# A change to a kernel

A Trainium2 kernel in raw Bass. Each change is traced through the code before it is run; then its result is given, and at the end why.

## The inputs

From the reference program:

~~~python
kernel_name = 'mk_perceiver_d4_seqx_r8_d1c990'
~~~

The reference program's inputs, by name, type and shape:

~~~text
x: float32 [1, 64, 256]
ctx_2048: float32 [1, 6272, 256]
mask_BxS2_ff1: float32 [1, 6272]
mask_BxSx4224_bf0: bool [1, 64, 528]
L0_xattn_Wq: float32 [256, 256]
L0_xattn_bq: float32 [256]
L0_xattn_Wk: float32 [256, 256]
L0_xattn_bk: float32 [256]
L0_xattn_Wv: float32 [256, 256]
L0_xattn_bv: float32 [256]
L0_xattn_Wqf: float32 [64, 16]
L0_xattn_Wkf: float32 [64, 16]
L0_xattn_Wo: float32 [256, 256]
L0_xattn_bo: float32 [256]
L0_attn_Wqkv: float32 [256, 768]
L0_attn_bqkv: float32 [768]
L0_attn_Wo: float32 [256, 256]
L0_attn_bo: float32 [256]
L0_ffn_router_weight: float32 [8, 256]
L0_ffn_sh_gate: float32 [1024, 256]
L0_ffn_sh_up: float32 [1024, 256]
L0_ffn_sh_down: float32 [256, 1024]
L0_ffn_r_gate: float32 [128, 256]
L0_ffn_r_up: float32 [128, 256]
L0_ffn_r_down: float32 [256, 128]
L1_xattn_Wq: float32 [256, 256]
L1_xattn_bq: float32 [256]
L1_xattn_Wkv: float32 [256, 512]
L1_xattn_bkv: float32 [512]
L1_xattn_Wp: float32 [256, 256]
L1_xattn_bp: float32 [256]
L1_attn_w_qkv: float32 [256, 768]
L1_attn_b_qkv: float32 [768]
L1_attn_w_out: float32 [256, 256]
L1_attn_b_out: float32 [256]
L1_ffn_gate_weight: float32 [8, 256]
L1_ffn_gate_lora_A: float32 [16, 256]
L1_ffn_gate_lora_B: float32 [8, 16]
L1_ffn_gate_up_proj: float32 [8, 256, 256]
L1_ffn_down_proj: float32 [8, 128, 256]
L1_ffn_gup_lora_A: float32 [8, 16, 256]
L1_ffn_gup_lora_B: float32 [8, 256, 16]
L1_ffn_down_lora_A: float32 [8, 16, 128]
L1_ffn_down_lora_B: float32 [8, 256, 16]
L2_xattn_ln_w: float32 [256]
L2_xattn_ln_b: float32 [256]
L2_xattn_wq: float32 [2048, 256]
L2_xattn_wq_scale: float32 []
L2_xattn_q_in_scale: float32 [256]
L2_xattn_wqx: float32 [2048, 256]
L2_xattn_wqx_scale: float32 []
L2_xattn_qx_in_scale: float32 [256]
L2_xattn_wk: float32 [1024, 256]
L2_xattn_wk_scale: float32 []
L2_xattn_k_in_scale: float32 [256]
L2_xattn_wv: float32 [1024, 256]
L2_xattn_wv_scale: float32 []
L2_xattn_v_in_scale: float32 [256]
L2_xattn_w_kv_x: float32 [2048, 256]
L2_xattn_qln_w: float32 [128]
L2_xattn_qln_b: float32 [128]
L2_xattn_kln_w: float32 [128]
L2_xattn_kln_b: float32 [128]
L2_xattn_qxln_w: float32 [128]
L2_xattn_qxln_b: float32 [128]
L2_xattn_kxln_w: float32 [128]
L2_xattn_kxln_b: float32 [128]
L2_xattn_wproj: float32 [256, 4096]
L2_xattn_proj_w_scale: float32 []
L2_xattn_proj_in_scale: float32 []
L2_xattn_proj_smooth: float32 [4096]
L2_attn_Wq: float32 [256, 256]
L2_attn_bq: float32 [256]
L2_attn_Wk: float32 [64, 256]
L2_attn_bk: float32 [64]
L2_attn_Wv: float32 [64, 256]
L2_attn_bv: float32 [64]
L2_attn_Wo: float32 [256, 256]
L2_attn_bo: float32 [256]
L2_ffn_ln1_w: float32 [256]
L2_ffn_ln2_w: float32 [256]
L2_ffn_Wq: float32 [256, 256]
L2_ffn_Wk: float32 [256, 256]
L2_ffn_Wv: float32 [256, 256]
L2_ffn_Wo: float32 [256, 256]
L2_ffn_A: float32 [256, 16]
L2_ffn_B: float32 [16, 1024]
L2_ffn_W_in_base: float32 [1024, 256]
L2_ffn_W_up_base: float32 [1024, 256]
L2_ffn_W_down: float32 [256, 1024]
L3_xattn_wq: float32 [256, 256]
L3_xattn_wk: float32 [256, 256]
L3_xattn_wv: float32 [256, 256]
L3_xattn_wo: float32 [256, 256]
L3_attn_Wq: float32 [256, 256]
L3_attn_bq: float32 [256]
L3_attn_Wk: float32 [256, 256]
L3_attn_bk: float32 [256]
L3_attn_Wv: float32 [256, 256]
L3_attn_bv: float32 [256]
L3_attn_convq_w: float32 [256, 1, 3]
L3_attn_convq_b: float32 [256]
L3_attn_convk_w: float32 [256, 1, 3]
L3_attn_convk_b: float32 [256]
L3_attn_ssm_kernel: float32 [256, 256]
L3_attn_D_skip: float32 [256]
L3_attn_Wo: float32 [256, 256]
L3_attn_bo: float32 [256]
L3_ffn_shared_w1: float32 [2, 256, 176]
L3_ffn_shared_b1: float32 [2, 176]
L3_ffn_shared_w2: float32 [2, 176, 256]
L3_ffn_shared_b2: float32 [2, 256]
L3_ffn_routed_w1: float32 [16, 256, 176]
L3_ffn_routed_b1: float32 [16, 176]
L3_ffn_routed_w2: float32 [16, 176, 256]
L3_ffn_routed_b2: float32 [16, 256]
L3_ffn_centroids: float32 [16, 256]
L3_ffn_bias: float32 [16]
~~~

## The kernel

This version passes the check below. Parts that the changes do not touch are left out, as marked.

~~~python
from contextlib import ExitStack
import numpy as np
import concourse.bass as bass
from concourse import mybir
ALU = mybir.AluOpType
ACT = mybir.ActivationFunctionType
AX = mybir.AxisListType.X
F32 = mybir.dt.float32
BF16 = mybir.dt.bfloat16
U32 = mybir.dt.uint32
T = 64
D = 256
KT = D // 128
# ... lines 14 to 29 left out
PAIRS = NH // 2
# ... lines 31 to 33 left out
NQ = 2 * GROUPS
NE = 18
FF = 176
FH = FF // 2
# ... lines 38 to 50 left out
def k_major(m):
    k, n = m.shape
    return m.reshape(k // 128, 128, n).transpose(1, 0, 2).reshape(128, -1)
def rows(m):
    out = np.zeros((128, m.shape[1]), np.float32)
    out[:m.shape[0]] = m
    return out
# ... lines 58 to 63 left out
def expert_columns(a):
    e, r, i = a.shape
    out = np.zeros((i, e, e, r), np.float32)
    for n in range(e):
        out[:, n, n, :] = a[n].T
    return out.reshape(i, -1)
def column(v):
    return v.reshape(-1, 128).T
def by_head(w):
# ... lines 73 to 81 stand in the diff
    + [(2, "f0_gate", 2048), (2, "f0_up", 2048), (2, "f0_routed", 784), (2, "f0_down", 2048)]
    + [(3, "x1", 1024), (4, "a1", 2048)]
    + [(5, "f1_gate", 280), (5, "f1_lora", 1792)] + [(5, f"f1_experts{n}", 1536) for n in range(4)]
    + [(6, "x2_qx0", 2048), (6, "x2_qx1", 2048), (6, "x2_q0", 2048), (6, "x2_q1", 2048), (6, "x2_k", 2048),
       (6, "x2_v", 2048), (6, "x2_kx", 2048), (6, "x2_vx", 2048)]
    + [(6, f"x2_proj{n}", 2048) for n in range(4)]
# ... lines 88 to 94 stand in the diff
    cat = lambda *p: np.concatenate(p, 1)
    last = int(name[-1]) if name[-1].isdigit() else 0
    half = lambda n, i: k_major(np.ascontiguousarray(a[n][1024 * i:1024 * (i + 1)].T))
    if name == "pre":
        return cat(tr("L0_xattn_Wk"), k_major(cat(a["L0_xattn_Wv"].T, a["L1_xattn_Wkv"])))
# ... lines 100 to 124 left out
    if name.startswith("f1_experts"):
        two = [cat(k_major(a["L1_ffn_gate_up_proj"][e]), a["L1_ffn_down_proj"][e]) for e in (2 * last, 2 * last + 1)]
# ... lines 127 to 148 left out
    if name == "f2_gate":
        return tr("L2_ffn_W_in_base")
    if name == "f2_up":
        return tr("L2_ffn_W_up_base")
    if name == "f2_down":
        return tr("L2_ffn_W_down")
    if name == "x3":
        return cat(*(tr(f"L3_xattn_{w}") for w in ("wq", "wk", "wv", "wo")))
    if name == "a3":
# ... lines 158 to 169 stand in the diff
    r = {"bv0": a["L0_xattn_bv"], "bo0": a["L0_xattn_bo"], "a0_qkv": a["L0_attn_bqkv"], "a0_out": a["L0_attn_bo"],
         "kv1": a["L1_xattn_bkv"], "q1": a["L1_xattn_bq"], "out1": a["L1_xattn_bp"],
         "a1_qkv": by_head(a["L1_attn_b_qkv"][None])[0], "a1_out": a["L1_attn_b_out"],
         "a2_qkv": np.concatenate([a["L2_attn_bq"], for_query_groups(a["L2_attn_bk"]).ravel(),
                                   for_query_groups(a["L2_attn_bv"]).ravel()]),
         "a2_out": a["L2_attn_bo"], "a3_out": a["L3_attn_bo"], "f3_bias": a["L3_ffn_bias"]}
    qkv = [n for n, _ in ROW_BIASES if n.endswith("_qkv")]
    part = lambda n, i: r[n][D * i:D * (i + 1)]
# ... lines 178 to 189 stand in the diff
         "head_ln": np.stack([x2(n) for n in ("qln_w", "qln_b", "kln_w", "kln_b", "qxln_w", "qxln_b",
                                              "kxln_w", "kxln_b")], 1),
         "smooth": column(x2("proj_smooth")),
         "scales": np.broadcast_to(np.array([np.asarray(s).reshape(()) for s in scalars], np.float32), (128, 6)),
         "ln1_w": column(a["L2_ffn_ln1_w"]), "ln2_w": column(a["L2_ffn_ln2_w"]),
         "a3_b": np.concatenate([column(a["L3_attn_" + n]) for n in ("bq", "bk", "bv")], 1),
# ... lines 196 to 203 stand in the diff
             ("heads16", 8), ("heads8", 16), ("neg_half", 1), ("earlier8", 64), ("earlier16", 256),
             ("rope1", 8), ("rope2", 16), ("two_heads", 2), ("dft", 2 * FREQ), ("idft", 2 * T))
def rope_table(angle):
    cos, sin = np.cos(angle), np.sin(angle)
    return np.tile(np.concatenate([cos, cos, -sin, sin], 1), (2, 1))
# ... lines 209 to 228 left out
    return np.concatenate([rows(np.asarray(c[n], np.float32)) for n, _ in CONSTANTS], 1)
# ... lines 230 to 249 left out
def perceiver(nc, io, first=0, last=11):
# ... lines 251 to 255 left out
    pieces = [p for p in PIECES if runs(p[0]) or (p[0] == -1 and sweep)]
    piece_no = {n: k for k, (_, n, _) in enumerate(pieces)}
# ... lines 258 to 261 left out
    with ExitStack() as stack:
        def sb(name, shape, dt=F32):
# ... lines 264 to 271 stand in the diff
                           ("f2_attn_ready", 8, 1), ("x3_factor_ready", 9, 1), ("a3_kv_ready", 10, 1), ("a3_product_ready", 10, 1), ("a3_y_ready", 10, 1)),
# ... lines 273 to 286 left out
            "logits_psum": (("f0_logits_psum", 2, 1), ("f1_logits_psum", 5, 1), ("f3_logits_psum", 11, 1)),
# ... lines 288 to 303 stand in the diff
        }
        shared_by = {name: by for by, signals in shared.items() for name, _, _ in signals}
        def sem(name):
            name = shared_by.get(name, name)
            if name not in sems:
                sems[name] = stack.enter_context(nc.semaphore(name))
            return sems[name]
        def since(name, n):
            for other, s, times in shared[shared_by[name]]:
                if other == name:
                    return n
                if runs(s):
                    n = n + times
# ... lines 317 to 324 left out
        xnT = sb("xnT", [128, KT, 2, T])
# ... lines 326 to 332 left out
        S = sb("S", [128, SK])
# ... lines 334 to 340 left out
        ps = stack.enter_context(nc.psum_tensor("ps", [128, 8, 512], F32))
        psf = ps[:, :, :].rearrange("p b n -> p (b n)")
        def bank(b, n=512, p=128):
            return ps[0:p, b, 0:n]
        def C(name):
            a, w = constant_at[name]
            return consts[:, a:a + w]
        def V(name):
            a, w = column_at[name]
            return cols[:, a:a + w]
# ... lines 351 to 353 left out
        def scratch(a, n, p=128):
            return S[0:p, a:a + n]
        def cut(ap, *dims):
            if len(dims) == 2:
                return ap.rearrange("p (a b) -> p a b", a=dims[0])
            return ap.rearrange("p (a b c) -> p a b c", a=dims[0], b=dims[1])
        def spread(ap, axis, n):
            shape = list(ap.shape)
            return ap.unsqueeze(axis).broadcast_to(shape[:axis] + [n] + shape[axis:])
        late = [n for n, (_, name, _) in enumerate(pieces) if runs(9) and name in F3_LATE]
# ... lines 364 to 370 stand in the diff
            n = piece_no[name]
            if n in late:
                eng.wait_ge(sem("weights_late"), 16 * (late.index(n) + 1))
                return
            eng.wait_ge(sem(f"weights_in{n % NSLOT}"), 16 * (n // NSLOT + 1))
        weights_used = sem("weights_used")
        steps = {"dve": 0, "act": 0, "pool": 0}
        def link(eng, name, ins):
            steps[name] += 1
            ins.then_inc(sem(name + "_step"), 1)
            eng.wait_ge(sem(name + "_step"), steps[name])
# ... lines 382 to 405 left out
        def norm_pool(pool, n):
            k = norm_no[n]
            if k == 0:
                pool.wait_ge(sem("constants_in"), 16)
# ... lines 410 to 416 stand in the diff
            if transposed_no[n] == 0:
# ... lines 418 to 421 left out
            for k in range(KT):
                ins = pe.transpose(ps[:, 7, k * T:(k + 1) * T], src[:, k * 128:(k + 1) * 128], C("ident")[0:T, 0:T])
            ins.then_inc(sem("normT_psum"), 1)
        def norm_scalar(act, n):
            act.wait_ge(sem("normT_psum"), transposed_no[n] + 1)
            act.copy(xnT[:, :, 0, :], cut(bank(7, KT * T), KT, T)).then_inc(sem("normT_ready"), 1)
# ... lines 428 to 433 left out
        def residual_vector(dve, s, product, ready):
            dve.wait_ge(*ready)
            if s in biased:
                dve.wait_ge(sem("x_biased"), biased.index(s) + 1)
            link(dve, "dve", dve.tensor_tensor(x[:, :], x[:, :], product, ALU.add))
# ... lines 439 to 457 left out
        def out_scalar(act, s):
            k = outs.index(s)
            act.wait_ge(sem("attendedT_psum"), k + 1)
            act.copy(attendedT[:, :, :], cut(bank(7, KT * T), KT, T)).then_inc(sem("attendedT_ready"), 1)
# ... lines 462 to 486 left out
        def mha_tensor(pe, s, n, meanwhile=None):
# ... lines 488 to 492 left out
            for k in range(KT):
                of_dims = cut(w[:, 768 * k:768 * k + 768], 3, D)
                for c in range(2):
                    ins = pe.matmul(ps[rows_of(c), 0, :], xnT[:, k, 0, :], of_dims[:, c:3:2 - c, :], start=k == 0, stop=k == KT - 1,
                                    skip_group_check=True)
# ... lines 498 to 509 left out
            for c in range(2):
                pe.wait_ge(sem("mha_keys_ready"), 2 * u + c + 1)
                for half in range(2):
                    part = keys[:, half, mha_part(g, c), :].rearrange("p h t -> p (h t)")
                    ins = pe.matmul(ps[rows_of(half), m_scores_bank[c], 0:g // 2 * T], m_qT[:, half, :], part, start=not masked, stop=True,
                                    skip_group_check=True)
# ... lines 516 to 536 left out
            pe.wait_ge(sem("attended"), outs.index(s) + 1)
            pe.transpose(ps[:, 7, 0:128], m_attended, C("ident")).then_inc(sem("attendedT_psum"), 1)
            project_out(pe, s, w[:, 1536:2048], MHA[s]["piece"])
        def mha_vector(dve, s):
# ... lines 541 to 545 left out
                ins = dve.tensor_tensor(m_qkv, bank(0), R(m["bias"], 128)[:, 0:2 * D], ALU.add)
# ... lines 547 to 562 left out
            dve.tensor_copy(values[0:T, :, 0:d], v[0:T, :, 0, :]).then_inc(sem("untold"), 1)
# ... lines 564 to 566 left out
            dve.tensor_scalar(m_qT, qT, m["scale"], None, ALU.mult).then_inc(sem("untold"), 1)
# ... lines 568 to 626 left out
        def rows_of(c):
            return slice(T * c, T * c + T)
# ... lines 629 to 674 left out
            pe.wait_ge(sem("f0_hidden"), since("f0_hidden", 1))
            for m in range(4):
                pe.transpose(ps[:, 2, 128 * m:128 * m + 128], f0_act[:, 128 * m:128 * m + 128], C("ident"))
            pe.wait_ge(sem("f0_hidden"), since("f0_hidden", 2))
            pe.transpose(ps[:, 3, 0:T], f0_small, C("ident")[0:T, 0:T]).then_inc(sem("f0_hT_psum"), 1)
            pe.wait_ge(sem("f0_hT"), since("f0_hT", 1))
# ... lines 681 to 693 left out
                dve.wait_ge(sem("f0_tanh"), since("f0_tanh", part + 1))
                if part == 0:
                    dve.wait_ge(sem("f0_part_psum"), 2)
                silu_vector(dve, hidden, g, u, sem("f0_hidden"))
# ... lines 698 to 715 left out
            act.activation(f0_act, bank(0), ACT.Tanh, scale=0.5).then_inc(sem("f0_tanh"), 1)
            act.wait_ge(sem("f0_hidden_psum"), since("f0_hidden_psum", 1))
            act.activation(f0_small, ps[0:T, 4, 0:128], ACT.Tanh, scale=0.5).then_inc(sem("f0_tanh"), 1)
            narrow_values(act, 6, 7, 8)
            act.wait_ge(sem("f0_hT_psum"), since("f0_hT_psum", 1))
            act.copy(f0_h, cut(bank(2), 4, 2 * T)).then_inc(sem("f0_hT"), 1)
# ... lines 722 to 737 left out
        def f1_tensor(pe):
# ... lines 739 to 757 left out
            def up(n):
                weights_here(pe, f"f1_experts{n}")
                if n >= 2:
                    pe.wait_ge(sem("f1_hidden"), since("f1_hidden", n - 1))
# ... lines 762 to 769 left out
            def turn(n):
                pe.wait_ge(sem("f1_hidden"), since("f1_hidden", n + 1))
                if n >= 2:
                    pe.wait_ge(sem("f1_hT"), since("f1_hT", n - 1))
                pe.transpose(ps[:, 6 + n % 2, 0:2 * T], f1_act[n % 2], C("ident")).then_inc(sem("f1_hT_psum"), 1)
            def down(n):
                pe.wait_ge(sem("f1_hT"), since("f1_hT", n + 1))
                for i in range(2):
                    e = 2 * n + i
                    pe.matmul(ps[rows_of(i), 1, 128:256], f1_h[:, e, :], f1_down_a[:, 128 * e:128 * e + 128], start=n == 0, stop=n == 3,
                              skip_group_check=True)
                if n >= 2:
                    pe.wait_ge(sem("f1_added"), since("f1_added", n - 1))
# ... lines 783 to 786 left out
                ins.then_inc(sem("f1_expert_psum"), 1)
                pe.wait_ge(sem("f1_expert_psum"), since("f1_expert_psum", n + 1))
# ... lines 789 to 799 left out
            pe.transpose(ps[:, 0, 64:64 + T], f1_down_low, C("ident")[0:T, 0:T]).then_inc(sem("f1_down_lowT_psum"), 1)
            pe.wait_ge(sem("f1_down_lowT_ready"), since("f1_down_lowT_ready", 1))
# ... lines 802 to 824 left out
                dve.wait_ge(sem("f1_expert_psum"), since("f1_expert_psum", n + 1))
# ... lines 826 to 830 left out
                ins.then_inc(sem("f1_added"), 1)
                dve.wait_ge(sem("f1_added"), since("f1_added", n + 1))
            for n in range(4):
                dve.wait_ge(sem("f1_tanh"), since("f1_tanh", n + 1))
                b = bank(2 + n % 2, 256)
                silu_vector(dve, f1_act[n % 2], b[:, 0:128], b[:, 128:256], sem("f1_hidden"))
# ... lines 837 to 839 left out
            dve.wait_ge(sem("f1_expert_psum"), since("f1_expert_psum", 4))
# ... lines 841 to 846 left out
        def f1_scalar(act):
# ... lines 848 to 853 left out
                    act.wait_ge(sem("f1_hT_psum"), since("f1_hT_psum", n - 1))
                act.activation(f1_act[n % 2], bank(2 + n % 2, 128), ACT.Tanh, scale=0.5)\
                   .then_inc(sem("f1_tanh"), 1)
            def copy(n):
                act.wait_ge(sem("f1_hT_psum"), since("f1_hT_psum", n + 1))
                act.copy(f1_h[:, 2 * n:2 * n + 2, :], cut(ps[:, 6 + n % 2, 0:2 * T], 2, T)).then_inc(sem("f1_hT"), 1)
# ... lines 860 to 864 left out
            act.wait_ge(sem("f1_down_lowT_psum"), since("f1_down_lowT_psum", 1))
            act.copy(f1_down_lowT, ps[:, 0, 64:64 + T]).then_inc(sem("f1_down_lowT_ready"), 1)
# ... lines 867 to 878 left out
        def f2_tensor(pe):
# ... lines 880 to 902 left out
            pe.transpose(ps[0:16, 2, 0:T], f2_mod, C("ident")[0:T, 0:T]).then_inc(sem("f2_modT_psum"), 1)
            busy(pe, 2, 3)
            pe.wait_ge(sem("f2_modT_ready"), since("f2_modT_ready", 1))
# ... lines 906 to 911 left out
            pe.wait_ge(sem("f2_hidden"), since("f2_hidden", 1))
            for m in range(4):
                ins = pe.transpose(ps[:, 0, 128 * m:128 * m + 128], f2_act[:, 128 * m:128 * m + 128], C("ident"))
            ins.then_inc(sem("f2_hiddenT_psum"), 1)
            pe.wait_ge(sem("f2_hiddenT"), since("f2_hiddenT", 1))
            weights_here(pe, "f2_down")
            split_down(pe, 6, f2_h, W("f2_down")).then_inc(sem("f2_out_psum"), 1)
            pe.wait_ge(sem("f2_out_psum"), since("f2_out_psum", 1))
            pe.sem_inc(weights_used, 1)
        def f2_vector(dve):
# ... lines 922 to 924 left out
            dve.wait_ge(sem("projected"), outs.index(8) + 1)
# ... lines 926 to 928 left out
            dve.wait_ge(sem("f2_gate_tanh"), since("f2_gate_tanh", 1))
            dve.wait_ge(sem("f2_ups_psum"), since("f2_ups_psum", 1))
            silu_vector(dve, f2_act, f2_g, f2_u, sem("f2_hidden"))
            norm_scale(dve, 8, xn)
            link(dve, "dve", dve.tensor_tensor(x[:, :], x[:, :], xn[:, :], ALU.add))
            residual_vector(dve, 8, bank(6, D, T), (sem("f2_out_psum"), since("f2_out_psum", 1)))
            link(dve, "dve", dve.tensor_tensor(x[:, :], x[:, :], ps[rows_of(1), 6, 0:D], ALU.add))
        def f2_scalar(act):
# ... lines 937 to 946 left out
            act.copy(f2_attnT, src).then_inc(sem("f2_attnT_ready"), 1)
            act.wait_ge(sem("f2_low_psum"), since("f2_low_psum", 1))
            act.activation(f2_mod, ps[0:T, 0, 0:16], ACT.Tanh).then_inc(sem("f2_tanh"), 1)
            act.wait_ge(sem("f2_modT_psum"), since("f2_modT_psum", 1))
            act.copy(f2_modT, ps[0:16, 2, 0:T]).then_inc(sem("f2_modT_ready"), 1)
            act.wait_ge(sem("f2_hidden_psum"), since("f2_hidden_psum", 1))
            act.activation(f2_act, f2_g, ACT.Tanh, scale=0.5).then_inc(sem("f2_gate_tanh"), 1)
            act.wait_ge(sem("f2_hiddenT_psum"), since("f2_hiddenT_psum", 1))
            act.copy(f2_h, cut(bank(0), 4, 2 * T)).then_inc(sem("f2_hiddenT"), 1)
# ... lines 956 to 967 left out
        def a3_tensor(pe):
# ... lines 969 to 1002 left out
            ins.then_inc(sem("a3_out_psum"), 1)
            pe.wait_ge(sem("a3_out_psum"), since("a3_out_psum", 1))
            pe.sem_inc(weights_used, 1)
        def a3_vector(dve):
# ... lines 1007 to 1014 left out
                    ins = dve.tensor_scalar(out, ps[:, 0, (2 * i + k) * T:(2 * i + k + 1) * T], V("a3_b")[:, 2 * i + k:2 * i + k + 1],
                                            None, ALU.add)
# ... lines 1017 to 1023 left out
                            ins = dve.tensor_scalar(out, src, weight, V("conv_b")[:, 2 * i + k:2 * i + k + 1], ALU.mult, ALU.add)
# ... lines 1025 to 1040 left out
                ins = dve.scalar_tensor_tensor(a3_y[:, k, :], a3_kv[:, k, :], V("d_skip")[:, k:k + 1], ps[:, 4, k * T:(k + 1) * T],
                                               ALU.mult, ALU.add)
            link(dve, "dve", ins)
            dve.tensor_tensor(a3_y, a3_y, a3_conv[:, 0, :, :], ALU.mult).then_inc(sem("a3_y_ready"), 1)
            residual_vector(dve, 10, bank(6, D, T), (sem("a3_out_psum"), since("a3_out_psum", 1)))
        def a3_scalar(act):
            norm_scalar(act, 10)
            act.wait_ge(sem("a3_kvN_psum"), since("a3_kvN_psum", 1))
            act.copy(a3_kvN, ps[0:T, 1, 0:D]).then_inc(sem("a3_kvN_ready"), 1)
# ... lines 1050 to 1054 left out
        STAGES[10] = (a3_tensor, a3_vector, a3_scalar, a3_pool)
        f3_s, f3_chosen = scratch(0, 16, T), scratch(16, 16, T)
# ... lines 1057 to 1125 stand in the diff
            link(dve, "dve", dve.tensor_tensor(f3_s, f3_s, R("f3_bias"), ALU.add))
            rank_vector(dve, f3_s, 16, 4, C("earlier16"), f3_greater, f3_equal, f3_chosen)
            link(dve, "dve", dve.tensor_tensor(f3_s, f3_s, f3_chosen, ALU.mult))
            link(dve, "dve", dve.tensor_reduce(f3_sum, f3_s, AX, ALU.add))
            link(dve, "dve", dve.tensor_scalar(f3_sum, f3_sum, 1e-8, None, ALU.max))
            link(dve, "dve", dve.reciprocal(f3_sum, f3_sum))
# ... lines 1132 to 1180 stand in the diff
        sw_kT = cut(scratch(2048, 2 * TWO), KT, TWO)
        sw_features = scratch(2560, 2048, TILE).rearrange("p (r s n) -> p r s n", r=4, s=2)
# ... lines 1183 to 1206 left out
        def sweep_tensor(pe):
# ... lines 1208 to 1290 left out
            last = 2 * (NC - 1)
            keys_T(last, 0, 0, subs(NC - 1), NC // 2 + 1)
            pair_step(last, 0, 0, 0, subs(NC - 1))
            pe.wait_ge(sem("sw_keysT"), last)
# ... lines 1295 to 1297 left out
            pe.wait_ge(sem("sw_keysT"), last + 1)
            pe.wait_ge(sem("sw_v1_used"), last + 1)
# ... lines 1300 to 1303 left out
        def sweep_scalar(act):
            def copy_kT(pair, n):
# ... lines 1306 to 1308 left out
                for o in range(KT):
                    act.activation(sw_kT[:, o, 0:n * TILE], ps[:, sw_keys_bank, TWO * o:TWO * o + n * TILE], ACT.Identity,
                                   bias=V("bk0")[:, o:o + 1]).then_inc(sem("sw_kT"), 1)
# ... lines 1312 to 1315 left out
            def relu(pair, n):
                act.wait_ge(sem("sw_features_psum"), pair + 1)
                if not (isinstance(pair, int) and pair == 0):
                    act.wait_ge(sem("sw_added"), pair)
                src = ps[0:TILE, sw_features_bank:sw_features_bank + 4, :].rearrange("p r (s n) -> p r s n", s=2)
                act.activation(sw_features[:, :, 0:n, :], src[:, :, 0:n, :], ACT.Relu).then_inc(sem("sw_features"), 1)
# ... lines 1322 to 1331 left out
            last = 2 * (NC - 1)
            pair_step(last, subs(NC - 1))
            copy_keysT(last, subs(NC - 1))
            act.wait_ge(sem("sw_added"), last + 1)
            act.copy(sw_sums_copy, cut(bank(sw_sums_bank, 256), KT, 128)).then_inc(sem("sw_sums_copied"), 1)
# ... lines 1337 to 1361 left out
                   .then_inc(sem("untold"), 1)
# ... lines 1363 to 1602 left out
        def x1_vector(dve):
# ... lines 1604 to 1614 left out
            by_pair = cut(x1_step, PAIRS, 2)
# ... lines 1616 to 1631 left out
                    ins.then_inc(sem("untold"), 1)
# ... lines 1633 to 1672 left out
        def x1_scalar(act):
            norm_scalar(act, 3)
            def exp(j, e):
# ... lines 1676 to 1678 left out
                act.activation(x1_probs(j, e).bitcast(mybir.dt.int16), x1_scores_of[j % 2][:, a:a + n], ACT.Exp, scale=x1_row_step[:, j:j + 1],
                               bias=x1_bias[j % 2], accum_out=x1_sum[j % 2][:, e:e + 1]).then_inc(sem("x1_exp"), 1)
# ... lines 1681 to 1731 left out
        def x2_tensor(pe):
# ... lines 1733 to 1735 left out
            def block(i):
                name, which, _ = x2_blocks[i]
# ... lines 1738 to 1740 left out
                for k in range(KT):
                    heads = W(name)[:, 1024 * k:1024 * k + 1024].rearrange("p (j e n) -> p j e n", e=2, n=GD)
                    for e in range(2):
                        ins = pe.matmul(ps[rows_of(e), i, :], x2_in[:, which, k, :], heads[:, :, e, :], start=k == 0, stop=k == KT - 1,
                                        skip_group_check=True)
# ... lines 1746 to 1748 left out
            def turn(i):
                pe.wait_ge(sem("x2_block_normed"), i + 1)
                if i >= 2:
                    pe.wait_ge(sem("x2_heads_ready"), i - 1)
                for h in range(4):
                    ins = pe.transpose(ps[:, 6 + i % 2, 128 * h:128 * h + 128], x2_normed[i % 2][:, h, :], C("ident"))
                ins.then_inc(sem("x2_block_turned"), 1)
# ... lines 1756 to 1827 left out
                pe.transpose(ps[:, 4, 0:128], x2_lanes_top, C("ident")).then_inc(sem("x2_topT_psum"), 1)
# ... lines 1829 to 1924 left out
        def x2_vector(dve):
            norm_twice_vector(dve, 6.5, LN_EPS)
            link(dve, "dve", dve.reciprocal(x2_inv_scale, V("in_scale")))
            scales = V("scales")[:, 0:3]
# ... lines 1929 to 1994 left out
            def scale(g, c, weighed):
# ... lines 1996 to 2022 left out
                dve.tensor_scalar(x2_diag, C("ident"), x2_small[:, 0:1], 128.0, ALU.mult, ALU.mult).then_inc(sem("x2_diag"), 1)
# ... lines 2024 to 2148 left out
        def x2_scalar(act):
# ... lines 2150 to 2154 left out
            def normalise(i):
                act.wait_ge(sem("x2_block_shift"), i - 1)
                act.wait_ge(sem("x2_block_turned"), i - 1)
                for h in range(4):
                    ins = act.activation(x2_normed[i % 2][:, h, :], ps[:, i, 128 * h:128 * h + 128], ACT.Identity,
                                         scale=x2_block_inv[i][:, h:h + 1], bias=x2_block_shift[i][:, h:h + 1])
                ins.then_inc(sem("x2_block_normed"), 1)
            def take_heads(i):
                act.wait_ge(sem("x2_block_turned"), i + 1)
                t = x2_blocks[i][2]
                act.activation(x2_block_heads[i], ps[:, 6 + i % 2, :], ACT.Identity, scale=x2_ln_scale[:, t:t + 1],
                               bias=V("head_ln")[:, 2 * t + 1:2 * t + 2]).then_inc(sem("x2_heads_ready"), 1)
# ... lines 2167 to 2171 left out
                act.activation(x2_v, bank(5), ACT.Copy, scale=V("scales")[:, 3:4]).then_inc(sem("x2_v_ready"), 1)
# ... lines 2173 to 2178 left out
            def core_take():
                act.wait_ge(sem("x2_core_out_psum"), since("x2_core_out_psum", 1))
                by_pair = x2_cat[:, 0:NQ, :].rearrange("p (j e h) t -> p j e (h t)", e=2, h=2)
# ... lines 2182 to 2257 left out
            pool.memset(ctx_and_ones[:, :, D:D + 1], 1.0).then_inc(sem("untold"), 1)
# ... lines 2259 to 2288 left out
        def x3_tensor(pe):
# ... lines 2290 to 2319 left out
            def turn(p):
                pe.wait_ge(sem("x3_exp"), since("x3_exp", p + 1))
                if p >= 2:
                    pe.wait_ge(sem("x3_probsT"), since("x3_probsT", p - 1))
                b = 4 + p % 2
                if p == X3_PAIRS:
                    pe.transpose(ps[0:TILE, b, 0:T], x3_rest[:, 0:TILE], C("ident")[0:T, 0:T])
                    ins = pe.transpose(ps[0:T, b, T:2 * T], x3_rest[:, TILE:TILE + T], C("ident")[0:T, 0:T])
                else:
                    for s in range(SUB):
                        a = CHUNK * p + TILE * s
                        ins = pe.transpose(ps[:, b, 128 * s:128 * s + 128], S[:, a:a + TILE], C("ident"))
                ins.then_inc(sem("x3_probsT_psum"), 1)
# ... lines 2333 to 2357 left out
        def x3_vector(dve):
# ... lines 2359 to 2380 left out
            dve.tensor_tensor(x3_fold, C("ident")[:, 0:T], C("ident")[:, T:128], ALU.add).then_inc(sem("untold"), 1)
# ... lines 2382 to 2411 left out
            residual_vector(dve, 9, bank(6, D, T), (sem("projected"), outs.index(9) + 1))
        def x3_scalar(act):
            norm_scalar(act, 9)
            for n, (out, src) in enumerate(((x3_qT, cut(ps[:, 0, 0:KT * T], KT, T)), (x3_kT, cut(ps[:, 4, 0:KT * T], KT, T)),
                                            (x3_v, bank(5, D, T)))):
                act.wait_ge(sem("x3_qkv_psum"), since("x3_qkv_psum", n + 1))
                act.copy(out, src).then_inc(sem("x3_qkv"), 1)
# ... lines 2419 to 2427 left out
            act.activation(x3_factor, x3_factor, ACT.Exp).then_inc(sem("x3_factor_exp"), 1)
# ... lines 2429 to 2435 left out
        def reload_ctxN(sp):
            if runs(3):
                sp.wait_ge(sem("attended"), outs.index(3) + 1)
# ... lines 2439 to 2441 left out
        def _(sp):
            n_first = min(len(pieces), NSLOT)
            def load(n):
                _, name, w = pieces[n]
                a = piece_from[name]
                sp.dma_start(W(name), io["weights"][:, a:a + w]).then_inc(sem(f"weights_in{n % NSLOT}"), 16)
                if name == "f1_lora":
# ... lines 2449 to 2452 left out
                                x1_turn(sp, j, e)
# ... lines 2454 to 2460 stand in the diff
            def load_late(n):
                _, name, w = pieces[n]
                a = piece_from[name]
                sp.dma_start(W(name), io["weights"][:, a:a + w]).then_inc(sem("weights_late"), 16)
            if sweep:
                a, n_keys = piece_from["pre"], KT * D
                sp.dma_start(W("pre")[:, 0:n_keys], io["weights"][:, a:a + n_keys]).then_inc(sem("key_weights_in"), 16)
                SWEEP_LOADS[0](sp, 0)
                sp.dma_start(W("pre")[:, n_keys:], io["weights"][:, a + n_keys:a + pieces[0][2]]).then_inc(sem("weights_in0"), 16)
# ... lines 2470 to 2494 left out
        def _(pe):
# ... lines 2496 to 2503 left out
        def _(dve):
# ... lines 2505 to 2516 left out
        def _(act):
# ... lines 2518 to 2531 left out
        def _(pool):
# ... lines 2533 to 2549 left out
~~~

## The check

Each version is built for the chip and then run in the instruction-level simulator with its race detector on. The run must end, and the outputs must be finite and agree with the reference within bounds. A version can fail by a data race, a semaphore race, a deadlock, NaN or inf, wrong values, a read of memory that it has not written, or a refusal by the build. The simulator fills memory that was never written with NaN and refuses most reads of bytes that still belong to an earlier tile.

## Change 1, to the kernel above

~~~diff
--- before.py
+++ after.py
@@ -73,9 +73,16 @@
     return w.reshape(-1, NH, 3, HD).transpose(0, 2, 1, 3).reshape(-1, 3 * D)
 def for_query_groups(w):
     return np.repeat(w.reshape(8, 1, 8, -1), 4, axis=1).reshape(D, -1)
-F3_EXPERTS = 2 * (KT * FF + 2 * D)
-F3_GATE = KT * 16 + D
-F3_LATE = [f"f3_experts{n}" for n in range(3, NE // 2)]
+F3_PAIRS = NE // 2
+F3_ORDER = [F3_PAIRS - 1] + list(range(F3_PAIRS - 1))
+F3_COLUMNS = F3_PAIRS * FF
+F3_TILES = -(-F3_COLUMNS // 128)
+F3_UP_WIDTH = 2 * KT * FF
+F3_GATE = KT * 16 + D + FF
+F3_UP = (("f3_up0", 0, 2), ("f3_up1", 2, 4), ("f3_up2", 4, 6), ("f3_up3", 6, F3_PAIRS))
+F3_DOWN = (("f3_down0", 0, 7), ("f3_down1", 7, F3_TILES))
+F3_LATE = ["f3_up3", "f3_down0", "f3_down1"]
+F3_GROUPS = -(-F3_TILES // 4)
 PIECES = (
     [(-1, "pre", 2048), (-1, "pre_features", 512)]
     + [(0, "x0", 1536), (1, "a0", 2048)]
@@ -88,7 +95,8 @@
     + [(7, "a2", 2048), (8, "f2_attn", 2048), (8, "f2_mod", 1056), (8, "f2_gate", 2048), (8, "f2_up", 2048),
        (8, "f2_down", 2048)]
     + [(9, "x3", 2048), (10, "a3", 2048)]
-    + [(11, f"f3_experts{n}", F3_EXPERTS + (F3_GATE if n == 0 else 0)) for n in range(NE // 2)]
+    + [(11, n, F3_UP_WIDTH * (b - a) + (F3_GATE if a == 0 else 0)) for n, a, b in F3_UP]
+    + [(11, n, 2 * D * (b - a)) for n, a, b in F3_DOWN]
 )
 def pack_piece(name, a):
     tr = lambda n: k_major(np.ascontiguousarray(a[n].T))
@@ -158,12 +166,18 @@
         return cat(*(tr(f"L3_attn_{w}") for w in ("Wq", "Wk", "Wv", "Wo")))
     w1 = np.concatenate([a["L3_ffn_routed_w1"], a["L3_ffn_shared_w1"]], 0)
     w2 = np.concatenate([a["L3_ffn_routed_w2"], a["L3_ffn_shared_w2"]], 0)
-    two = [2 * last, 2 * last + 1]
-    halves = [rows(w2[e].reshape(2, FH, D).transpose(1, 0, 2).reshape(FH, 2 * D)) for e in two]
-    experts = cat(k_major(np.concatenate([w1[e] for e in two], 1)), *halves)
-    if last > 0:
-        return experts
-    return cat(experts, tr("L3_ffn_centroids"), rows(np.concatenate([a["L3_ffn_routed_b2"], a["L3_ffn_shared_b2"]], 0)))
+    if name.startswith("f3_up"):
+        _, first, end = F3_UP[last]
+        up = [k_major(np.concatenate([w1[2 * F3_ORDER[m]], w1[2 * F3_ORDER[m] + 1]], 1)) for m in range(first, end)]
+        if first > 0:
+            return cat(*up)
+        b1, b2 = [rows(np.concatenate([a[f"L3_ffn_routed_{b}"], a[f"L3_ffn_shared_{b}"]], 0)) for b in ("b1", "b2")]
+        return cat(*up, tr("L3_ffn_centroids"), b2, b1)
+    _, first, end = F3_DOWN[last]
+    joined = np.zeros((128 * F3_TILES, 2, D), np.float32)
+    for m, pair in enumerate(F3_ORDER):
+        joined[FF * m:FF * m + FF] = w2[2 * pair:2 * pair + 2].transpose(1, 0, 2)
+    return k_major(joined.reshape(128 * F3_TILES, 2 * D)[128 * first:128 * end])
 ROW_BIASES = (("bv0", D), ("bo0", D), ("a0_qkv", 3 * D), ("a0_out", D), ("kv1", 2 * D), ("q1", D), ("out1", D),
               ("a1_qkv", 3 * D), ("a1_out", D), ("a2_qkv", 3 * D), ("a2_out", D), ("a3_out", D), ("f3_bias", 16))
 def pack_row_biases(a):
@@ -178,12 +192,10 @@
     row = lambda i: np.concatenate([np.concatenate([part(n, i), part(n, 2), part(n, 2)]) if n in qkv else r[n] for n, _ in ROW_BIASES])
     return np.ascontiguousarray(np.repeat(np.stack([row(0), row(1)]), T, axis=0))
 COLUMNS = (("bk0", 2), ("bq0", 2), ("ln_w", 2), ("ln_b", 2), ("in_scale", 8), ("head_ln", 8), ("smooth", 32),
-           ("scales", 6), ("ln1_w", 2), ("ln2_w", 2), ("a3_b", 6), ("conv_w", 12), ("conv_b", 4), ("d_skip", 2),
-           ("f3_b1", 36))
+           ("scales", 6), ("ln1_w", 2), ("ln2_w", 2), ("a3_b", 6), ("conv_w", 12), ("conv_b", 4), ("d_skip", 2))
 def pack_columns(a):
     x2 = lambda n: a["L2_xattn_" + n]
     scalars = [x2(n) for n in ("wq_scale", "wk_scale", "wqx_scale", "wv_scale", "proj_in_scale", "proj_w_scale")]
-    b1 = np.concatenate([a["L3_ffn_routed_b1"], a["L3_ffn_shared_b1"]], 0)
     c = {"bk0": column(a["L0_xattn_bk"]), "bq0": column(a["L0_xattn_bq"]),
          "ln_w": column(x2("ln_w")), "ln_b": column(x2("ln_b")),
          "in_scale": np.concatenate([column(x2(n + "_in_scale")) for n in ("qx", "q", "k", "v")], 1),
@@ -196,8 +208,7 @@
          "conv_w": np.concatenate([a[f"L3_attn_conv{n}_w"].reshape(2, 128, 3).transpose(1, 0, 2).reshape(128, 6)
                                    for n in "qk"], 1),
          "conv_b": np.concatenate([column(a[f"L3_attn_conv{n}_b"]) for n in "qk"], 1),
-         "d_skip": column(a["L3_attn_D_skip"]),
-         "f3_b1": rows(b1.reshape(18, 2, FH).transpose(2, 0, 1).reshape(FH, 36))}
+         "d_skip": column(a["L3_attn_D_skip"])}
     return np.ascontiguousarray(np.concatenate([c[n] for n, _ in COLUMNS], 1).astype(np.float32))
 FREQ = T + 1
 CONSTANTS = (("ident", 128), ("mean128", 128), ("tri", T), ("tri_10000", T), ("tri_neg", T),
@@ -264,8 +275,8 @@
             return stack.enter_context(nc.sbuf_tensor(name, shape, dt))
         sems = {}
         shared = {
-            "hiddenT_psum": (("f0_hT_psum", 2, 1), ("f1_hT_psum", 5, 4), ("f2_hiddenT_psum", 8, 1), ("f3_hT_psum", 11, NE // 2)),
-            "hiddenT": (("f0_hT", 2, 1), ("f1_hT", 5, 4), ("f2_hiddenT", 8, 1), ("f3_relu", 11, NE // 2)),
+            "hiddenT_psum": (("f0_hT_psum", 2, 1), ("f1_hT_psum", 5, 4), ("f2_hiddenT_psum", 8, 1), ("f3_hT_psum", 11, F3_GROUPS)),
+            "hiddenT": (("f0_hT", 2, 1), ("f1_hT", 5, 4), ("f2_hiddenT", 8, 1), ("f3_hT", 11, F3_GROUPS)),
             "once_psum": (("f2_ups_psum", 8, 1), ("f2_attnT_psum", 8, 1), ("a3_filter_psum", 10, 1), ("a3_kvN_psum", 10, 1),
                           ("a3_spectrum_psum", 10, 1), ("a3_long_psum", 10, 1)),
             "once_ready": (("x2_core_shifted", 6, 1), ("x2_core_probs", 6, 1),
@@ -288,16 +299,16 @@
             "logits_shifted": (("f0_shifted", 2, 1), ("f1_shifted", 5, 1)),
             "logits_exp": (("f0_router_exp", 2, 1), ("f1_router_exp", 5, 1), ("f3_exp", 11, 1)),
             "hidden_psum": (("f0_hidden_psum", 2, 1), ("f1_gates_psum", 5, 4), ("f2_hidden_psum", 8, 1),
-                            ("f3_hidden_psum", 11, NE // 2)),
-            "gates_tanh": (("f0_tanh", 2, 2), ("f1_tanh", 5, 4), ("f2_gate_tanh", 8, 1)),
-            "hidden": (("f0_hidden", 2, 2), ("f1_hidden", 5, 4), ("f2_hidden", 8, 1), ("f3_copied", 11, NE // 2)),
-            "expert_psum": (("f1_expert_psum", 5, 4), ("f3_expert_psum", 11, NE // 2)),
-            "expert_added": (("f1_added", 5, 4), ("f3_added", 11, NE // 2)),
+                            ("f3_hidden_psum", 11, F3_PAIRS)),
+            "gates_tanh": (("f0_tanh", 2, 2), ("f1_tanh", 5, 4), ("f2_gate_tanh", 8, 1), ("f3_first", 11, 1)),
+            "hidden": (("f0_hidden", 2, 2), ("f1_hidden", 5, 4), ("f2_hidden", 8, 1), ("f3_gated", 11, F3_PAIRS - 1)),
+            "expert_psum": (("f1_expert_psum", 5, 4),),
+            "expert_added": (("f1_added", 5, 4),),
             "out_psum": (("f0_out_psum", 2, 1), ("f1_lora_psum", 5, 1), ("x2_out_psum", 6, 1), ("f2_out_psum", 8, 1),
-                         ("a3_out_psum", 10, 1), ("f3_bias_psum", 11, 1)),
+                         ("a3_out_psum", 10, 1), ("f3_out_psum", 11, 1)),
             "low_psum": (("f1_low_psum", 5, 1), ("f2_low_psum", 8, 1)),
-            "narrowT_psum": (("f1_down_lowT_psum", 5, 1), ("f2_modT_psum", 8, 1), ("f3_gatesT_psum", 11, 1)),
-            "narrowT_ready": (("f1_down_lowT_ready", 5, 1), ("f2_modT_ready", 8, 1), ("f3_gatesT_ready", 11, 1)),
+            "narrowT_psum": (("f1_down_lowT_psum", 5, 1), ("f2_modT_psum", 8, 1)),
+            "narrowT_ready": (("f1_down_lowT_ready", 5, 1), ("f2_modT_ready", 8, 1)),
             "x2_heads_psum": (("x2_const_psum", 6, 2), ("x2_core_psum", 6, 1), ("x2_coreT_psum", 6, 1), ("x2_core_out_psum", 6, 1)),
             "x2_heads_step": (("x2_const_ready", 6, 2), ("x2_v_ready", 6, 1), ("x2_core_exp", 6, 1), ("x2_coreT", 6, 1),
                               ("x2_core_done", 6, 1)),
@@ -364,7 +375,7 @@
         def W(name):
             n = piece_no[name]
             if n in late:
-                a = pieces[n][2] * late.index(n)
+                a = sum(pieces[i][2] for i in late[:late.index(n)])
                 return keysT[:, :, :].rearrange("p k n -> p (k n)")[:, a:a + pieces[n][2]]
             return ring[:, n % NSLOT, 0:pieces[n][2]]
         def weights_here(eng, name):
@@ -410,7 +421,7 @@
             pool.wait_ge(sem("var_ready"), k + 1)
             pool.tensor_tensor(rstd[:, :], var_eps[:, :], C("neg_half")[0:T, :], ALU.pow).then_inc(sem("rstd_ready"), 1)
         BUSY_NORM = {1: (9, 4), 2: (9, 4), 3: (10, 3), 4: (9, 3), 5: (8, 4), 6.5: (9, 3), 7: (9, 4), 8.5: (9, 4), 9: (9, 3),
-                     10: (4, 1), 11: (9, 3)}
+                     10: (4, 1), 11: (2, 5)}
         BUSY_OUT = {0: (8, 3), 1: (2, 5), 3: (3, 5), 4: (2, 5), 7: (2, 5), 9: (2, 5)}
         BUSY_MHA = {1: (3, 4, 4), 4: (7, 4, 4), 7: (7, 5, 6), 8: (2, 4, 4)}
         def norm_tensor(pe, n, src=xn):
@@ -1057,69 +1068,70 @@
         f3_sum = scratch(32, 1, T)
         f3_gates, f3_gatesT = scratch(36, NE, T), scratch(64, T, NE)
         f3_greater, f3_equal = cut(scratch(128, 256, T), 16, 16), cut(scratch(384, 256, T), 16, 16)
-        f3_hidden = [scratch(640 + FF * i, FF) for i in range(2)]
-        f3_h = [scratch(1024 + 4 * T * i, 4 * T, FH).rearrange("p (i e t) -> p i e t", i=2, e=2) for i in range(2)]
-        f3_pair_gates = scratch(1600, NE // 2)
-        f3_sums, f3_upper = scratch(1616, D), scratch(1872, D, T)
-        f3_out = lambda n: ps[:, (5, 7, 0)[n % 3], 0:D]
+        f3_pair_gates = scratch(1600, F3_PAIRS)
+        f3_hidden = scratch(2700, F3_COLUMNS)
+        f3_hT = cut(scratch(4300, 128 * F3_TILES), F3_TILES, 128)
+        f3_tiles = lambda q: range(4 * q, min(4 * q + 4, F3_TILES))
+        f3_rows = lambda j: min(128, F3_COLUMNS - 128 * j)
+        f3_bank = lambda m: ps[:, m // 2, 256 * (m % 2):256 * (m % 2) + FF]
+        f3_with = lambda m: min(m // 2 * 2 + 2, F3_PAIRS)
         def f3_tensor(pe):
+            weights_here(pe, "f3_up0")
+            w = W("f3_up0")[:, 2 * F3_UP_WIDTH:]
+            b2, b1 = w[0:NE, KT * 16:KT * 16 + D], w[0:NE, KT * 16 + D:KT * 16 + D + FF]
+            for m, pair in enumerate(F3_ORDER):
+                for c in range(2):
+                    e = 2 * pair + c
+                    pe.matmul(f3_bank(m)[rows_of(c), :], C("ident")[0:NE, e:e + 1].broadcast_to([NE, T]), b1, start=m % 2 == 0, stop=False,
+                              skip_group_check=True)
             norm_tensor(pe, 11)
             normT_here(pe, 11)
-            weights_here(pe, "f3_experts0")
-            w = W("f3_experts0")[:, F3_EXPERTS:]
             for k in range(KT):
-                ins = pe.matmul(ps[0:T, 0, 0:16], xnT[:, k, 0, :], w[:, 16 * k:16 * k + 16], start=k == 0, stop=k == KT - 1)
+                ins = pe.matmul(ps[0:T, 7, D:D + 16], xnT[:, k, 0, :], w[:, 16 * k:16 * k + 16], start=k == 0, stop=k == KT - 1)
             ins.then_inc(sem("f3_logits_psum"), 1)
-            def hidden(n):
-                weights_here(pe, f"f3_experts{n}")
-                if n >= 2:
-                    pe.wait_ge(sem("f3_copied"), since("f3_copied", n - 1))
-                for k in range(KT):
-                    for e in range(2):
-                        a = 2 * FF * k + FF * e
-                        ins = pe.matmul(ps[T * e:T * e + T, 1 + n % 2, 0:FF], xnT[:, k, 0, :], W(f"f3_experts{n}")[:, a:a + FF],
-                                        start=k == 0, stop=k == KT - 1, skip_group_check=True)
-                ins.then_inc(sem("f3_hidden_psum"), 1)
-            def turn(n):
-                pe.wait_ge(sem("f3_copied"), since("f3_copied", n + 1))
-                if n >= 2:
-                    pe.wait_ge(sem("f3_relu"), since("f3_relu", n - 1))
-                for i in range(2):
-                    ins = pe.transpose(ps[0:FH, 3 + n % 2, 128 * i:128 * i + 128], f3_hidden[n % 2][:, FH * i:FH * i + FH], C("ident"))
+            for name, first, end in F3_UP:
+                weights_here(pe, name)
+                for m in range(first, end):
+                    for k in range(KT):
+                        for c in range(2):
+                            a = F3_UP_WIDTH * (m - first) + 2 * FF * k + FF * c
+                            ins = pe.matmul(f3_bank(m)[rows_of(c), :], xnT[:, k, 0, :], W(name)[:, a:a + FF], start=False, stop=k == KT - 1,
+                                            skip_group_check=True)
+                    ins.then_inc(sem("f3_hidden_psum"), 1)
+            def turn(q):
+                if q == 0:
+                    pe.wait_ge(sem("f3_first"), since("f3_first", 1))
+                pe.wait_ge(sem("f3_gated"), since("f3_gated", min(-(-512 * (q + 1) // FF), F3_PAIRS) - 1))
+                if q >= 2:
+                    pe.wait_ge(sem("f3_hT"), since("f3_hT", q - 1))
+                b = (5, 7)[q % 2]
+                for j in f3_tiles(q):
+                    n = f3_rows(j)
+                    ins = pe.transpose(ps[0:n, b, 128 * (j % 4):128 * (j % 4) + 128], f3_hidden[:, 128 * j:128 * j + n], C("ident"))
+                if q == F3_GROUPS - 1:
+                    pe.wait_ge(sem("f3_gates_ready"), 1)
+                    ins = pe.transpose(ps[0:NE, b, 448:512], f3_gates, C("ident")[0:T, 0:T])
                 ins.then_inc(sem("f3_hT_psum"), 1)
-            def output(n):
-                pe.wait_ge(sem("f3_relu"), since("f3_relu", n + 1))
-                if n >= 3:
-                    pe.wait_ge(sem("f3_added"), since("f3_added", n - 2))
-                for i in range(2):
-                    for e in range(2):
-                        a = 4 * FF + D * (2 * e + i)
-                        ins = pe.matmul(f3_out(n)[T * e:T * e + T, :], f3_h[n % 2][:, i, e, :], W(f"f3_experts{n}")[0:FH, a:a + D],
-                                        start=i == 0, stop=i == 1, skip_group_check=True)
-                ins.then_inc(sem("f3_expert_psum"), 1)
-            hidden(0)
-            hidden(1)
+            def output(q):
+                pe.wait_ge(sem("f3_hT"), since("f3_hT", q + 1))
+                for j in f3_tiles(q):
+                    name, first = [(name, first) for name, first, end in F3_DOWN if first <= j < end][0]
+                    if j == first:
+                        weights_here(pe, name)
+                    n = f3_rows(j)
+                    for c in range(2):
+                        a = 2 * D * (j - first) + D * c
+                        pe.matmul(ps[rows_of(c), 6, 0:D], f3_hT[0:n, j, T * c:T * c + T], W(name)[0:n, a:a + D], start=j == 0,
+                                  stop=c == 1 and j == F3_TILES - 1, skip_group_check=True)
             turn(0)
-            for n in range(NE // 2):
-                if n + 2 < NE // 2:
-                    hidden(n + 2)
-                if n + 1 < NE // 2:
-                    turn(n + 1)
-                output(n)
-                if n == 2:
-                    pe.wait_ge(sem("f3_gates_ready"), 1)
-                    pe.transpose(ps[0:NE, 6, D:D + T], f3_gates, C("ident")[0:T, 0:T]).then_inc(sem("f3_gatesT_psum"), 1)
-                if n == 3:
-                    pe.wait_ge(sem("f3_gatesT_ready"), since("f3_gatesT_ready", 1))
-                    pe.matmul(bank(6, D, T), f3_gatesT, w[0:NE, 32:288], start=True, stop=True).then_inc(sem("f3_bias_psum"), 1)
+            for q in range(F3_GROUPS):
+                if q + 1 < F3_GROUPS:
+                    turn(q + 1)
+                output(q)
+            pe.matmul(bank(6, D, T), f3_gatesT, b2, start=False, stop=True, skip_group_check=True).then_inc(sem("f3_out_psum"), 1)
         def f3_vector(dve):
             norm_vector(dve, 11)
             dve.memset(f3_gates[:, 16:NE], 1.0).then_inc(sem("f3_ones"), 1)
-            def copy(n):
-                dve.wait_ge(sem("f3_hidden_psum"), since("f3_hidden_psum", n + 1))
-                dve.tensor_copy(f3_hidden[n % 2], ps[:, 1 + n % 2, 0:FF]).then_inc(sem("f3_copied"), 1)
-            copy(0)
-            copy(1)
             dve.wait_ge(sem("f3_exp"), since("f3_exp", 1))
             link(dve, "dve", dve.tensor_scalar(f3_s, f3_s, 1.0, None, ALU.add))
             link(dve, "dve", dve.reciprocal(f3_s, f3_s))
@@ -1132,49 +1144,30 @@
             dve.wait_ge(sem("f3_ones"), 1)
             dve.tensor_scalar(f3_gates[:, 0:16], f3_s, f3_sum, None, ALU.mult).then_inc(sem("f3_gates_ready"), 1)
             dve.wait_ge(sem("f3_gates_ready"), 1)
-            by_pair = cut(f3_gates, NE // 2, 2)
-            for e in range(2):
-                link(dve, "dve", dve.tensor_copy(f3_pair_gates[T * e:T * e + T, :], by_pair[:, :, e]))
+            by_pair = cut(f3_gates, F3_PAIRS, 2)
+            for c in range(2):
+                link(dve, "dve", dve.tensor_copy(f3_pair_gates[rows_of(c), :], by_pair[:, :, c]))
+            for m in range(1, F3_PAIRS):
+                pair = F3_ORDER[m]
+                dve.wait_ge(sem("f3_hidden_psum"), since("f3_hidden_psum", f3_with(m)))
+                dve.tensor_scalar(f3_hidden[:, FF * m:FF * m + FF], f3_bank(m), 0.0, f3_pair_gates[:, pair:pair + 1], ALU.max, ALU.mult)\
+                   .then_inc(sem("f3_gated"), 1)
             link(dve, "dve", dve.tensor_tensor(x[:, :], x[:, :], xn[:, :], ALU.add))
-            for n in range(NE // 2):
-                if n == NE // 2 - 1:
-                    residual_vector(dve, 11, bank(6, D, T), (sem("f3_bias_psum"), since("f3_bias_psum", 1)))
-                dve.wait_ge(sem("f3_expert_psum"), since("f3_expert_psum", n + 1))
-                if n == 0:
-                    ins = dve.tensor_scalar(f3_sums, f3_out(n), f3_pair_gates[:, 0:1], None, ALU.mult)
-                else:
-                    ins = dve.scalar_tensor_tensor(f3_sums, f3_out(n), f3_pair_gates[:, n:n + 1], f3_sums, ALU.mult, ALU.add)
-                ins.then_inc(sem("f3_added"), 1)
-                dve.wait_ge(sem("f3_added"), since("f3_added", n + 1))
-            link(dve, "dve", dve.tensor_copy(f3_upper, f3_sums[T:128, :]))
-            link(dve, "dve", dve.tensor_tensor(x[:, :], x[:, :], f3_sums[0:T, :], ALU.add))
-            link(dve, "dve", dve.tensor_tensor(x[:, :], x[:, :], f3_upper, ALU.add))
+            residual_vector(dve, 11, bank(6, D, T), (sem("f3_out_psum"), since("f3_out_psum", 1)))
+            link(dve, "dve", dve.tensor_tensor(x[:, :], x[:, :], ps[rows_of(1), 6, 0:D], ALU.add))
         def f3_scalar(act):
             norm_scalar(act, 11)
             act.wait_ge(sem("f3_logits_psum"), since("f3_logits_psum", 1))
-            act.activation(f3_s, ps[0:T, 0, 0:16], ACT.Exp, scale=-1.0).then_inc(sem("f3_exp"), 1)
-            def relu(n):
-                act.wait_ge(sem("f3_hT_psum"), since("f3_hT_psum", n + 1))
-                if n >= 2:
-                    act.wait_ge(sem("f3_expert_psum"), since("f3_expert_psum", n - 1))
-                for i in range(2):
-                    for e in range(2):
-                        k = 4 * n + 2 * e + i
-                        ins = act.activation(f3_h[n % 2][:, i, e, :], ps[0:FH, 3 + n % 2, 128 * i + T * e:128 * i + T * e + T], ACT.Relu,
-                                             bias=V("f3_b1")[0:FH, k:k + 1])
-                ins.then_inc(sem("f3_relu"), 1)
-            def copy(n):
-                act.wait_ge(sem("f3_hidden_psum"), since("f3_hidden_psum", n + 1))
-                act.wait_ge(sem("f3_copied"), since("f3_copied", n))
-                act.wait_ge(sem("f3_hT_psum"), since("f3_hT_psum", n - 1))
-                act.copy(f3_hidden[n % 2], ps[:, 1 + n % 2, 0:FF]).then_inc(sem("f3_copied"), 1)
-            for n in range(NE // 2):
-                relu(n)
-                if n == 3:
-                    act.wait_ge(sem("f3_gatesT_psum"), since("f3_gatesT_psum", 1))
-                    act.copy(f3_gatesT, ps[0:NE, 6, D:D + T]).then_inc(sem("f3_gatesT_ready"), 1)
-                if n + 2 < NE // 2:
-                    copy(n + 2)
+            act.activation(f3_s, ps[0:T, 7, D:D + 16], ACT.Exp, scale=-1.0).then_inc(sem("f3_exp"), 1)
+            act.wait_ge(sem("f3_hidden_psum"), since("f3_hidden_psum", f3_with(0)))
+            act.activation(f3_hidden[:, 0:FF], f3_bank(0), ACT.Relu).then_inc(sem("f3_first"), 1)
+            for q in range(F3_GROUPS):
+                act.wait_ge(sem("f3_hT_psum"), since("f3_hT_psum", q + 1))
+                b, tiles = (5, 7)[q % 2], f3_tiles(q)
+                if q == F3_GROUPS - 1:
+                    act.copy(f3_gatesT, ps[0:NE, b, 448:512]).then_inc(sem("untold"), 1)
+                n = f3_rows(tiles[-1])
+                act.copy(f3_hT[0:n, tiles[0]:tiles[-1] + 1, :], cut(ps[0:n, b, 0:128 * len(tiles)], len(tiles), 128)).then_inc(sem("f3_hT"), 1)
         STAGES[11] = (f3_tensor, f3_vector, f3_scalar, lambda pool: norm_pool(pool, 11))
         ds = bass.ds
         sw_ctxT = [cut(scratch(1024 * i, 1024), KT, CHUNK) for i in range(2)]
@@ -2454,7 +2447,7 @@
                     reload_ctxT(sp)
                 if name == "x2_vx":
                     reload_ctxN(sp)
-                if late and name == "f3_experts1":
+                if late and name == "f3_up1":
                     sp.wait_ge(sem("x3_scores_psum"), since("x3_scores_psum", X3_PAIRS + 1))
                     for k in late:
                         load_late(k)
~~~

### Trace

1. The hunks, in order.
 - Constants and `PIECES`: nine `f3_experts` pieces become `f3_up0..3` and `f3_down0..1`. The late list becomes three pieces.
 - `pack_piece`: new layouts for up and down. b2 and b1 go at the end of `f3_up0`.
 - `COLUMNS`: `f3_b1` goes.
 - `shared`: `f3_hT`, `f3_first`, `f3_gated` and `f3_out_psum` replace older signals.
 - `W`: late offsets become a running sum.
 - `BUSY_NORM[11]`: (9, 3) becomes (2, 5).
 - Stage 11: bias by matmul into banks 0–4, transposes in banks 5 and 7, sums in bank 6, new scratch at 2700 and 4300.
 - The late loads are triggered by `f3_up1`.

2. Widths. `F3_PAIRS`=9, columns 1584, tiles 13, groups 4, `F3_UP_WIDTH`=704. up0 is 1408+464=1872; up1 and up2 are 1408; up3 is 2112; down0 is 3584; down1 is 3072. Does 2112 overrun a 2048 slot? up3 is in `F3_LATE`, so with stage 9 running it goes to `keysT`. The late total is 8768, against six old pieces of 1728 = 10368, so it fits. Three pieces stay in the ring, as before, and up1 is the middle one. The `weights_late` waits are 16, 32 and 48 for up3, down0 and down1, in load order. Several DMAs share that semaphore, which on hardware can let an early count pass; the change only lowers their number from six to three.

3. Packing against reading. The up offset `704*(m-first)+352*k+176*c` matches `k_major` of a [256, 352] matrix. In up0, w starts at 1408: centroids 0–31, b2 32–287, b1 288–463, all read there. In down, row FF*m+i holds pair `F3_ORDER[m]`, and `512*(j-first)+256*c` matches [rows, 2, D]. Tile 12 has 1584-1536=48 rows, and both operands are cut to 48. The layouts agree.

4. Bias matmuls. The stationary operand is `ident[0:18, e:e+1]` broadcast to 64 columns, the moving one b1 [18, 176]; each of the 64 output rows is b1[e]. `start=m % 2 == 0`: m=0 clears bank 0 on rows 0–63 and then 64–127. m=1 has no start, its columns 256–431 have clear bits, and it overwrites. The Trainium skill's PSUM page says `first_mm` clears the bank on the written quadrants, and that a later group there should omit it; this code follows that. The hidden matmuls with `start=False` then add. m=8 starts bank 4.

5. Are banks 0–4 still being read when these early matmuls run, before `norm_tensor`? Stage 10's bank 4 read is in `scalar_tensor_tensor`, linked before the op that increments `a3_y_ready`. The output product needs that y, and PE then waits `a3_out_psum`. The `a3_tensor` waits are left out, but the other stage 10 reads feed the same chain. The filler of norm 11 moves off bank 3: read as (count, bank), since 9 and 10 cannot be banks, it goes to bank 5, first used in earnest by `turn(0)`.

6. Logits in bank 7, columns 256–271, follow `normT_here`, so ACT has copied the transposes out. The Exp reads them. `turn(1)` rewrites bank 7 only after five `f3_gated`, which DVE issues after its `f3_exp` wait.

7. Counts. `turn(0)`: ceil(512/176)=3, so 2 gated plus `f3_first` cover columns 0–527. `turn(1)`: 6-1=5, to column 1055. `turn(2)`: 9-1=8. `turn(3)`: 8. Totals: `f3_gated` 8, `f3_hT_psum` 4, `f3_hT` 4, `f3_hidden_psum` 9, `f3_first` 1, all equal to the table. `since(f3_first, 1)` is 2+4+1+1=8 in a full run. Bank reuse: `turn(2)` waits `f3_hT` 1, `turn(3)` waits 2.

8. Reads of the hidden banks. `f3_with(0)`=2, with(1)=2, with(2)=4, with(8)=9, so PE has finished both halves of a bank before any read. But ACT reads bank 0 columns 0–175 (`f3_first`) and DVE reads bank 0 columns 256–431 (m=1). Does anything order these two? DVE waits `f3_exp`, issued before ACT's Relu, and `f3_hidden_psum` 2; neither orders the reads. The PSUM page counts two reading engines on one bank and quadrant as a collision if simultaneous. In time, ACT needs only two pairs after the Exp, while DVE first runs the linked gate chain: add, reciprocal, bias, `rank_vector` over 16×16, sum, normalise, two copies. The Relu covers 176 columns, so overlap is unlikely. The two touch disjoint bytes and neither writes. This one stays open in form, closed only by time.

9. Gates. Pair 8 is experts 16 and 17, whose gates are set to 1.0, so a plain Relu for m=0 is right. For m≥1, `f3_pair_gates` is linked before use; `max` with the immediate 0.0, then `mult` by a [128, 1] pointer, is legal with one PSUM input. The output is the gated sum of relu(h+b1)w2, plus gates·b2.

10. The end. `turn(3)` waits `f3_gates_ready` and puts gates at bank 7 columns 448–511, beside tile 12 at 0–127. ACT copies `f3_gatesT` with `untold`, then `f3_hT`. Does PE's wait on `f3_hT` 4 cover the first copy? The ScalarE queue is strict FIFO by the Trainium skill, which says less about write completion; the printed kernel uses `untold` for writes told by a later signal. The b2 matmul adds into bank 6 rows 0–63 with `start=False`, after j=12 in order. DVE then waits `f3_out_psum` and adds both halves.

11. Does bank 6 still hold stage 10's residual when `output(0)` starts it? DVE read that before `norm_vector(11)`, on which PE's data depends.

12. Scratch. `f3_hidden` spans 2700–4283 and `f3_hT` 4300–5963; neither meets the other or the gates below 1609. `SK` is left out, but `S` also holds stage 3's full rows of scores, while `keysT` holds at least 10368 columns over KT=2, so at least 5184 keys; this suggests room without proving it. Tile 12's rows 48–127 are neither written nor read.

13. Removed waits: `f3_copied`, `f3_relu`, `f3_added` and the gatesT pair guarded double buffers that no longer exist; every pair now has its own columns. PE finishes all nine pairs before `turn(0)`, and ACT and DVE need only those, so no cycle appears.

14. Weighing: no certain fault was found. The riskiest new access is the unordered pair of reads in bank 0, separated by DVE's long gate chain; next come the unseen `SK` and the `f3_gatesT` handover, which the later `f3_hT` increment on the same queue closes. The forecast is a pass, with a bank conflict as the main alternative.

Verdict before the run: it passes the check (chance of passing: 73 in 100).

### Result

The version failed with a data race.

~~~text
PsumBankConflict: PSUM bank conflict (core 0): DVE READ(ps) and the earlier Activation READ(ps) both use PSUM bank 0, partitions 0-31, and nothing orders them: the earlier instruction is Activation instruction #578 and engine DVE is only synchronized with Activation instructions through #577.
Prior Instruction I-8011 : ACT Activation wait:S[hidden_psum]>=8 out=[dt.float32@S_set+2700:[[6272, 128], [1, 176]]] in=[dt.float32@ps_set:[[4096, 128], [1, 176]], 0, 1, 0] func=ActivationFunctionType.Relu  update:S[gates_tanh]++1
Current Instruction I-7122 : DVE TensorScalarPtr wait:S[hidden_psum]>=8 out=[dt.float32@S_set+2876:[[6272, 128], [1, 176]]] in=[dt.float32@ps_set+256:[[4096, 128], [1, 176]], 0, dt.float32@S_set+1600:[[6272, 128], [1, 1]]] op0=AluOpType.max reverse0=False op1=AluOpType.mult reverse1=False apply_transpose=False is_tensor_scalar_addr=False is_scalar_tensor_tensor=False is_tensor_tensor_scan=False negate_second_output=False  update:S[hidden]++1
~~~

## Trying a fix

Step 8 found this: I-8011 is the Relu behind `f3_first`, I-7122 the `m=1` gating, both reading bank 0 and both waiting only `hidden_psum` 8. DVE must wait for `f3_first` before its loop. Only bank 0 is split between ACT and DVE, so one wait suffices.

~~~diff
--- before.py
+++ after.py
@@ -1148,4 +1148,5 @@
             for c in range(2):
                 link(dve, "dve", dve.tensor_copy(f3_pair_gates[rows_of(c), :], by_pair[:, :, c]))
+            dve.wait_ge(sem("f3_first"), since("f3_first", 1))
             for m in range(1, F3_PAIRS):
                 pair = F3_ORDER[m]
~~~

DVE now reads bank 0 only after ACT's Relu has signalled completion. That Relu needs the Exp and two hidden pairs, nothing from the gating loop, so no cycle appears. The count adds one increment of `gates_tanh`, already used by PE. What remains is what the conflict may have hidden: the `f3_gatesT` handover through `untold`, the left-out `SK`, and numerical agreement. These look sound, so a pass is expected. Chance of passing: 88 in 100.

The patched version passed the check.

The run confirms that one wait clears the conflict and that nothing behind it fails the check; the patched version was not run on a chip. The message also settles the left-out `SK`: it shows a row of 6272 elements for `S`, and the new scratch ends at 5963. The patch cures the fault. It gives up the overlap of the two bank 0 reads and keeps the whole change. The forecast's "The count adds one increment of `gates_tanh`" is false: the patch adds a wait, and the Relu's increment came with change 1.

## Why change 1 failed

The rule is in the message and in the Trainium skill's PSUM page: two engines on one bank and quadrant collide, two reads included, even on disjoint columns. Before the change, DVE copied pairs 0 and 1, and ACT's `copy(n)` waited for `f3_copied` to reach `n` before it read the same two banks.

On a chip, overlapping reads would raise `PSUM_COLLISION` and mostly return wrong data. The long gate chain on DVE makes actual overlap unlikely, though nothing forbids it (not run).

The trace in hindsight. Step 8 found the pair and the missing order, then let it go: "This one stays open in form, closed only by time." It assumed that the length of DVE's gate chain counts as order, and that disjoint columns without a write lessen the danger. The stated check runs a race detector, and the page cited in that step includes reads against reads. The printed code already showed no DVE wait on `f3_first`; only PE's `turn(0)` has one. Step 14 then listed this as the riskiest access yet forecast a pass.

Step 13, "ACT and DVE need only those", is loose: both also need the logits, DVE's gating needs the gate chain, and ACT's copies need the later transposes. The same step says that the removed signals, the gatesT pair among them, guarded double buffers. In the old code the gatesT pair only handed over one transposed tile of gates, `f3_copied` and `f3_relu` also told PE that its input was ready, and `f3_added` guarded a rotation of three banks, 5, 7 and 0. Step 5 infers the order of the `BUSY_NORM` pair from its values; the body of `busy` is not printed. Step 2 notes the shared semaphore of the late loads and says that the change only lowers their number; a lower number does not settle that question.

To carry over. When a change puts two results into the same quadrants of one PSUM bank and two engines access them, look for a wait, or a chain of waits, that orders the two accesses, even if both only read separate columns. Elapsed time in a long instruction chain is not an order.
